# A change to a kernel

A Trainium2 kernel in Tile. Each change is traced through the code before it is run; then its result is given, and at the end why.

## The inputs

From the reference program:

~~~python
kernel_name = 'mk_conv_attn_hybrid_d2_conv_nhwc128_0ae400'
~~~

The reference program's inputs, by name, type and shape:

~~~text
x: float32 [4, 64, 64, 128]
L0_conv_in_proj_w: float32 [512, 128]
L0_conv_conv_w: float32 [256, 4]
L0_conv_conv_b: float32 [256]
L0_conv_x_proj_w: float32 [40, 256]
L0_conv_dt_proj_w: float32 [256, 8]
L0_conv_dt_proj_b: float32 [256]
L0_conv_A_log: float32 [256, 16]
L0_conv_D: float32 [256]
L0_conv_conv_w_b: float32 [256, 4]
L0_conv_conv_b_b: float32 [256]
L0_conv_x_proj_w_b: float32 [40, 256]
L0_conv_dt_proj_w_b: float32 [256, 8]
L0_conv_dt_proj_b_b: float32 [256]
L0_conv_A_log_b: float32 [256, 16]
L0_conv_D_b: float32 [256]
L0_conv_conv_w_s: float32 [256, 4]
L0_conv_conv_b_s: float32 [256]
L0_conv_x_proj_w_s: float32 [40, 256]
L0_conv_dt_proj_w_s: float32 [256, 8]
L0_conv_dt_proj_b_s: float32 [256]
L0_conv_A_log_s: float32 [256, 16]
L0_conv_D_s: float32 [256]
L0_conv_out_proj_w: float32 [128, 256]
L1_attn_rx_theta: float32 [8]
L1_attn_ry_theta: float32 [8]
L1_attn_w_comb: float32 [128, 128]
L1_attn_b_comb: float32 [128]
L1_attn_w1: float32 [512, 8]
L1_attn_b1: float32 [512]
L1_attn_w2: float32 [128, 512]
L1_attn_b2: float32 [128]
L1_attn_g1: float32 [128]
L1_attn_beta1: float32 [128]
L1_attn_g2: float32 [128]
L1_attn_beta2: float32 [128]
L1_ffn_gate_w: float32 [64, 128]
L1_ffn_gate_b: float32 [64]
L1_ffn_weight1: float32 [64, 129, 512]
L1_ffn_weight2: float32 [64, 513, 128]
~~~

## The kernel

This version passes the check below. Parts that the changes do not touch are left out, as marked.

~~~python
from contextlib import ExitStack
from itertools import chain
import math
import numpy as np
import concourse.bacc as bacc
import concourse.bass as bass
import concourse.tile as tile
from concourse import bass_utils, mybir
from concourse.masks import make_identity
F32 = mybir.dt.float32
AF = mybir.ActivationFunctionType
ALU = mybir.AluOpType
PSUM = bass.MemoryType.PSUM
P = 128
C = 128
L = 4096
NT = L // P
DI = 256
NS = 16
R = 8
SLICES = 16
BANKS = 5
ORDERS = {0: (0, 1, 2), 1: (1, 2, 0)}
T = 1024
NC = L // T
# ... lines 26 to 28 left out
H, D, FFN = 16, 8, 512
VW = 9
VJ = 60
QB = 512
# ... lines 33 to 37 left out
E = 64
TOP = 8
GE = 4
# ... lines 41 to 67 left out
PE = "pe"
# ... lines 69 to 71 left out
    more = True
# ... lines 73 to 85 left out
def turned(nc, a, turns, bias=None):
    if bias:
        nc.scalar.activation(turns, a, AF.Identity, scale=1.0 / (2.0 * math.pi), bias=bias[0])
        nc.scalar.activation(turns, turns, AF.Identity, bias=bias[1])
    else:
        nc.vector.tensor_scalar(turns, a, 1.0 / (2.0 * math.pi), ROUND, ALU.mult, ALU.add)
        nc.vector.tensor_scalar_sub(turns, turns, ROUND)
    nc.vector.scalar_tensor_tensor(a, turns, -TWO_PI_HI, a, ALU.mult, ALU.add)
    nc.vector.scalar_tensor_tensor(a, turns, -TWO_PI_LO, a, ALU.mult, ALU.add)
    if bias:
        nc.scalar.activation(a, a, AF.Abs)
    else:
        nc.vector.scalar_tensor_tensor(a, a, -1.0, a, ALU.mult, ALU.max)
# ... lines 99 to 104 left out
        return self.pool.tile([P, 512], F32, tag="bank", name=name)
# ... lines 106 to 112 left out
def scan_weights(nc, const, load, load_ps, ident, in_proj_w, out_proj_w, dirs):
# ... lines 114 to 117 left out
    ps = load_ps.tile([P, 512], F32, tag="ps", name="ps_in")
# ... lines 119 to 123 left out
    ps = load_ps.tile([P, 512], F32, tag="ps", name="ps_out")
# ... lines 125 to 128 left out
    for i, d in enumerate(dirs):
# ... lines 130 to 135 left out
            ps = load_ps.tile([P, 512], F32, tag="ps", name=f"ps_x{i}_{m}")
# ... lines 137 to 146 left out
        ps = load_ps.tile([P, 512], F32, tag="ps", name=f"ps_dt{i}")
# ... lines 148 to 153 left out
        w["D"] = const["all"].tile([P, DI // 32], F32, name=f"D{i}")
# ... lines 155 to 160 left out
            ps = load_ps.tile([P, 512], F32, tag="ps", name=f"ps_cv{i}_{k}")
            for m in range(2):
                cut = load.tile([P, C], F32, tag="cut", name=f"cut{i}_{k}_{m}")
# ... lines 164 to 175 left out
    while 0 not in inputs.normed:
# ... lines 177 to 183 left out
class Inputs:
    def __init__(self, tc, ctx, x, w_z, ws, cols, dram, ident):
        nc = self.nc = tc.nc
        self.x, self.w_z, self.ws, self.cols, self.dram, self.ident = x, w_z, ws, cols, dram, ident
        const = ctx.enter_context(tc.tile_pool(name="i_const", bufs=1))
        self.big = ctx.enter_context(tc.tile_pool(name="i_big", bufs=1))
        self.piece = ctx.enter_context(tc.tile_pool(name="i_piece", bufs=1))
        self.small = ctx.enter_context(tc.tile_pool(name="i_small", bufs=2))
        self.ps = ctx.enter_context(tc.tile_pool(name="i_ps", bufs=BANKS, space=PSUM))
        group = const.tile([P, 32, 4], F32, name="group")
        nc.gpsimd.memset(group, 0.25)
        nc.gpsimd.affine_select(
            out=group, in_=group, compare_op=ALU.is_ge, fill=0.0,
            base=0, pattern=[[-4, 32], [0, 4]], channel_multiplier=1,
        )
        nc.gpsimd.affine_select(
            out=group, in_=group, compare_op=ALU.is_ge, fill=0.0,
            base=3, pattern=[[4, 32], [0, 4]], channel_multiplier=-1,
# ... lines 202 to 204 left out
        self.held = 0
# ... lines 206 to 214 left out
    def pieces(self, images):
        for b in images:
            self.sz[b] = self.dram.tile([DI, L], F32, name=f"d_sz_{b}")
            yield self.norm(b)
            for turn, order in enumerate(orders(b)):
                if order == 2:
                    yield self.slices(b)
                for c in range(NC):
                    yield self.of_chunk(b, order, c)
                    third, at = divmod(turn * NC + c, 3)
# ... lines 225 to 241 left out
        for _ in range(6 if b else 1):
# ... lines 243 to 265 left out
        ps = yield from self.bank(f"gm_{b}")
# ... lines 267 to 273 left out
        ps = yield from self.bank(f"gv_{b}")
# ... lines 275 to 284 left out
    def slices(self, b):
# ... lines 286 to 288 left out
        to = xs[:, 3:].rearrange("p (j i) -> p j i", i=SLICES)
# ... lines 290 to 295 left out
    def gate(self, b, g):
# ... lines 297 to 299 left out
        for m in range(2):
            for i in range(2):
                at = 3 + g * T + i * 512
# ... lines 303 to 315 left out
    def of_chunk(self, b, order, c):
        while b not in self.normed or (order == 2 and b not in self.sliced):
            yield WAIT
        src = self.sliced[b] if order == 2 else self.normed[b]
        nc, w, key = self.nc, self.ws[order], f"{b}_{order}_{c}"
# ... lines 321 to 328 left out
        def reads(k, g):
            at = c * T + g * 512
# ... lines 331 to 351 left out
        for g, cut in enumerate(halves):
# ... lines 353 to 362 left out
        for m in range(2):
            for g, cut in enumerate(halves):
                at = 32 * (2 * m + g)
# ... lines 366 to 390 left out
class Scans:
    AHEAD = 2
    def __init__(self, tc, ctx, ws, ident, bank, dram):
        nc = self.nc = tc.nc
        self.ws, self.bank, self.dram = ws, bank, dram
        const = ctx.enter_context(tc.tile_pool(name="s_const", side="right", bufs=1))
        self.rows = ctx.enter_context(tc.tile_pool(name="s_rows", side="right", bufs=2))
        self.deep = ctx.enter_context(tc.tile_pool(name="s_deep", side="right", bufs=3))
        self.small = ctx.enter_context(tc.tile_pool(name="s_small", side="right", bufs=2))
# ... lines 400 to 407 left out
        self.sums, self.steps, self.stored, self.did = {}, {}, {}, set()
    def of_image(self, b, made, alone=False):
        nc = self.nc
        self.steps[b] = self.stored[b] = 0
        for order in range(1, 3):
# ... lines 413 to 416 left out
        spread, ends, tiles, stores = {}, {}, {}, []
# ... lines 418 to 431 left out
        def load(s):
# ... lines 433 to 437 left out
            at = 8 * (4 * k + j)
# ... lines 439 to 457 left out
        def inputs(s):
# ... lines 459 to 462 left out
            elif j % 2 == 0:
                tiles["du", s] = self.deep.tile([P, T], F32, tag="dB", bufs=3, name=f"dB_{b}_{s}")
            nc.vector.tensor_mul(tiles["du", s], du, spread[order, c, "B", j % 2])
        def step(s):
            order, c, k, j = steps[s]
            at = 4 * k + j
            dA, dB = tiles.pop(("delta", s)), tiles["du", s]
            tag = "dA" if alone and j % 2 else "h"
            h = self.deep.tile([P, T], F32, tag=tag, bufs=2, name=f"h_{b}_{s}")
            first = 0.0 if c == 0 else ends[order, c - 1][:, at : at + 1]
            nc.vector.tensor_tensor_scan(h, dA, dB, first, ALU.mult, ALU.add)
            if c < NC - 1:
                nc.gpsimd.tensor_copy(ends[order, c][:, at : at + 1], h[:, T - 1 :])
# ... lines 476 to 484 left out
            product(s)
        def product(s):
            order, c, k, j = steps[s]
            part, turn = divmod(4 * k + j - 8, 3)
            later = orders(b)[orders(b).index(order) + 1 :]
            chunk = (b, order, c + 1) if c + 1 < NC else (b, later[0], 0) if later else (b + 1, orders(b + 1)[0], 0)
            if part < 0 or turn == 1 or chunk not in made or early(*chunk):
                return
            of, m, at = made[chunk], part // 4, part % 4 * (T // 4)
            cut = slice(m * P, (m + 1) * P), slice(at, at + T // 4)
            if turn == 0:
                for name in ("delta", "u"):
                    t = self.extra.tile([P, T // 4], F32, tag=f"x_{name}", name=f"x_{name}_{b}_{s}")
                    nc.sync.dma_start(out=t, in_=of[name][cut])
                    tiles["x", name] = t
            else:
                t, u = tiles.pop(("x", "delta")), tiles.pop(("x", "u"))
                nc.vector.tensor_mul(t, t, u)
                nc.gpsimd.dma_start(out=of["du"][cut], in_=t)
        def total(s, y):
            order, c, k, j = steps[s]
            hC = tiles.pop(("du", s))
# ... lines 507 to 511 left out
        def out(s, y):
            order, c, k, j = steps[s]
            u = tiles.pop(("u", s - 3))
# ... lines 515 to 520 left out
            nc.vector.scalar_tensor_tensor(into, u, self.ws[order]["D"][:, k : k + 1], y, ALU.mult, ALU.add)
            self.stored[b] += 1
            if alone:
                stores.append(lambda: store(order, c, k, o, nc.sync))
            else:
                store(order, c, k, o, nc.gpsimd)
        def store(order, c, k, o, by):
            if order == 0:
                to = self.sums[b, order, c][32 * k : 32 * k + 32]
                by.dma_start(out=to.rearrange("p (g t) -> g p t", g=4), in_=o)
                return
            to = self.sums[b, order][32 * k : 32 * k + 32]
            for g in range(4):
                rows = o[32 * g : 32 * g + 32]
                if order == 1:
                    end = L - c * T - g * (T // 4)
                    by.dma_start(out=to[:, end - T // 4 : end], in_=rows)
                else:
                    n = T // 4 // SLICES
                    at = (4 * c + g) * n
                    by.dma_start(
                        out=to.rearrange("p (i j) -> p i j", i=SLICES)[:, :, at : at + n],
# ... lines 543 to 545 left out
        def have(s):
            while (b,) + steps[s][:2] not in made:
# ... lines 548 to 551 left out
        if b == 0:
            for w in self.ws:
                nc.scalar.activation(w["A"], w["A"], AF.Exp)
# ... lines 555 to 568 left out
        for s in range(n):
            if s + ahead < n:
                yield from have(s + ahead)
            turn = s % 4 if s >= 4 else None
            if turn == 1:
                while not self.bank.free:
                    self.did.add("wait")
# ... lines 576 to 579 left out
            if s + further < n:
                exp(s + further)
                self.did.add("exp")
            if turn in (1, 2):
                sums(s)
                self.did.add("sum")
            yield
            step(s)
            if turn == 2 and not alone:
                finish(s - 3, y)
            if turn == 0 and alone and s >= 8:
                finish(s - 5, y)
            if turn == 2 and stores:
                stores.pop()()
# ... lines 594 to 597 left out
        while not self.bank.free:
            self.did.add("wait")
# ... lines 600 to 608 left out
class Attention:
    def __init__(self, tc, ctx, w, gate, cols, ident, bank, dram, t1, w_out, scans, sz, x):
        nc = self.nc = tc.nc
        gate_w, gate_b = gate
        self.tc, self.cols, self.ident, self.bank, self.dram, self.t1 = tc, cols, ident, bank, dram, t1
        self.w_out, self.scans, self.sums, self.sz, self.x = w_out, scans, scans.sums, sz, x
        const = ctx.enter_context(tc.tile_pool(name="a_const", bufs=1))
        self.half_pi = column(nc, const, math.pi / 2.0, "a_half_pi")
# ... lines 617 to 620 left out
        self.theta = rows("rx_theta", D)
# ... lines 622 to 624 left out
        self.cos_ry = const.tile([D, 3], F32, name="cos_ry")
# ... lines 626 to 628 left out
        self.w1 = const.tile([D, FFN], F32, name="w1")
# ... lines 630 to 634 left out
        with tc.tile_pool(name="a_load", bufs=1) as load, tc.tile_pool(
            name="a_load_ps", bufs=2, space=PSUM
        ) as load_ps:
            raw = load.tile([P, C], F32, name="raw_comb")
            nc.sync.dma_start(out=raw, in_=w["w_comb"])
            ps = load_ps.tile([P, 512], F32, tag="ps", name="ps_comb")
            nc.tensor.transpose(ps[:, :C], raw, ident)
            nc.vector.tensor_copy(self.w_comb, ps[:, :C])
            raw = load.tile([P, 4, D], F32, name="raw_w1")
            nc.sync.dma_start(out=raw, in_=w["w1"].rearrange("(f p) d -> p f d", p=P))
            ps = load_ps.tile([P, 512], F32, tag="ps", name="ps_w1")
            for f in range(4):
                nc.tensor.transpose(ps[:D, f * P : (f + 1) * P], raw[:, f, :], ident)
            nc.vector.tensor_copy(self.w1, ps[:D])
            raw = load.tile([P, FFN], F32, name="raw_w2")
            nc.sync.dma_start(out=raw, in_=w["w2"])
            ps = load_ps.tile([P, 512], F32, tag="ps", name="ps_w2")
            for f in range(4):
                nc.tensor.transpose(ps[:, f * P : (f + 1) * P], raw[:, f * P : (f + 1) * P], ident)
            nc.vector.tensor_copy(self.w2.rearrange("p f c -> p (f c)"), ps)
            raw = load.tile([E, C], F32, name="raw_gate")
            nc.scalar.dma_start(out=raw, in_=gate_w)
            ps = load_ps.tile([P, 512], F32, tag="ps", name="ps_gate")
            nc.tensor.transpose(ps[:, :E], raw, ident[:E, :E])
            nc.vector.tensor_copy(self.gate, ps[:, :E])
        self.small = ctx.enter_context(tc.tile_pool(name="a_small", bufs=2))
        self.u, self.q, self.v, self.context, self.total, self.t2 = {}, {}, {}, {}, {}, {}
        self.xn, self.logits, self.angled, self.whole, self.closed = {}, {}, {}, {}, {}
        self.lag, self.cut = 0, False
        self.round = column(nc, const, ROUND, "round"), column(nc, const, -ROUND, "minus_round")
    def begin(self, loop):
        tc = self.tc
# ... lines 667 to 673 stand in the diff
        nc, self.ahead = self.nc, ahead
        self.one = ctx.enter_context(self.tc.tile_pool(name=f"a_one{n}", bufs=1))
        self.n, self.hidden = n, 0
        self.values = []
        for i in range(2 if opening else 0):
            v_g = self.one.tile([P, 4, 4, VJ], F32, tag=f"v_g{i}", name=f"v_g{n}_{i}")
            nc.gpsimd.memset(v_g, 0.0)
            heads = v_g[:, :, :, : 4 * VW].rearrange("p j t (k e) -> p j t k e", e=VW)
            for j in range(4):
                nc.gpsimd.memset(heads[:, j, :, :, D], 1.0)
            self.values.append((v_g, [heads[:, j, :, :, :D] for j in range(4)]))
    def piece(self, shape, tag, name):
        return self.one.tile(shape, F32, tag=tag, bufs=self.n, name=name)
    def tokens(self, b, g, angles):
        nc = self.nc
        xin = self.x[b].rearrange("(t p) c -> p t c", p=P)
        to = self.t1[b].rearrange("(t p) c -> p t c", p=P)
        cut, tiles = slice(g * 512, (g + 1) * 512), slice(g * 4, g * 4 + 4)
        c, part = divmod(g, T // 512)
        while self.scans.stored[b] < min(8 * (2 * NC + c + 1) + 2, 8 * 3 * NC):
            yield WAIT
        srcs = [(self.sums[b, 1], cut), (self.sums[b, 2], cut), (self.sums[b, 0, c], slice(part * 512, part * 512 + 512))]
# ... lines 696 to 698 left out
        for m in range(2):
            rows = slice(m * P, (m + 1) * P)
            parts = []
            for i, (src, cols) in enumerate(srcs + [(self.sz[b], cut)]):
# ... lines 703 to 705 left out
                parts.append(t)
# ... lines 707 to 709 left out
            for t, op in zip(parts[1:], (ALU.add, ALU.add, ALU.mult)):
                nc.vector.tensor_tensor(y, y, t, op)
            ys.append(y)
        yield
        for half in range(2):
            ps = yield from self.bank.take(f"out_{b}_{g}_{half}")
            for k in range(2):
                at = slice((2 * half + k) * P, (2 * half + k + 1) * P)
                for m in range(2):
                    nc.tensor.matmul(
                        ps[:, k * P : (k + 1) * P], ys[m][:, at], self.w_out[:, m, :], start=(m == 0), stop=(m == 1)
# ... lines 721 to 725 left out
        nc.gpsimd.dma_start(out=to[:, tiles, :], in_=x_g)
# ... lines 727 to 730 left out
        nc.vector.tensor_tensor(
            a.rearrange("p (h d) -> p h d", d=D), u.rearrange("p t (h d) -> p (t h) d", d=D),
            self.theta.unsqueeze(1).to_broadcast([P, 4 * H, D]), ALU.add,
        )
        yield
        turns = self.piece([P, 4 * H, D], "x1", name=f"turn_{b}_{g}")
        turned(nc, a, turns.rearrange("p h d -> p (h d)"), self.round if self.n == 4 else None)
# ... lines 738 to 743 left out
        for _ in range(n * self.lag):
# ... lines 745 to 760 left out
    def opening(self, b):
        self.u[b] = self.dram.tile([P, NT, C], F32, name=f"d_un_{b}")
        self.v[b] = self.dram.tile([P, 4, NT, VJ], F32, name=f"d_v_{b}")
        self.q[b] = self.dram.tile([H, 6, D, L], F32, name=f"d_q_{b}")
        self.angled[b] = 0
        angles, parts = [], []
        for half in range(2):
            angles.append(self.one.tile([P, 4, 512], F32, tag="h", bufs=self.n - 1, name=f"ang_{b}_{half}"))
            parts.append([self.tokens(b, 4 * half + g, angles[half]) for g in range(4)] + [self.heads(b, half, angles[half])])
            if self.n == 2:
                yield from flow(parts.pop(), 2, 3)
        yield from flow((piece for part in parts for piece in part), self.n, 3)
    def heads(self, b, half, angles):
        while self.angled[b] < 4 * half + 4:
            yield WAIT
        for _ in range(4 if self.n == 2 else 1):
            yield
        self.nc.scalar.activation(angles, angles, AF.Sin, bias=self.half_pi, scale=-1.0)
# ... lines 779 to 781 left out
    def rings(self, b, g, a):
        nc = self.nc
        cut = slice(g * 4, g * 4 + 4)
        a = a.rearrange("p (h d) -> p h d", d=D)
        v_g, values = self.values[g % 2]
        ring = self.piece([P, 4 * H, D], "x1", name=f"ring_{b}_{g}")
        copy = nc.scalar.copy if self.n == 4 else nc.vector.tensor_copy
        copy(ring[:, :, 1], a[:, :, 1])
        for d in range(2, D):
            nc.vector.tensor_mul(ring[:, :, d], ring[:, :, d - 1], a[:, :, d])
        copy(ring[:, :, 0], ring[:, :, D - 1])
        nc.vector.tensor_mul(ring[:, :, 1:], ring[:, :, 1:], a[:, :, 0:1].to_broadcast([P, 4 * H, D - 1]))
        by_j = ring.rearrange("p (t k j) d -> j p t k d", t=4, j=4)
        for j in range(4):
            copy(values[j], by_j[j])
        nc.gpsimd.dma_start(out=self.v[b][:, :, cut, :], in_=v_g)
        high, low = (t.rearrange("p h d -> p (h d)") for t in (a, ring))
        yield
        yield
        ps = yield from self.bank.take(f"qT_{b}_{g}")
        for t in range(4):
            nc.tensor.transpose(ps[:, t * P : (t + 1) * P], low[:, t * P : (t + 1) * P], self.ident)
        yield
        bits = mybir.dt.uint32
        nc.vector.tensor_single_scalar(high.bitcast(bits), ps.bitcast(bits), HIGH, ALU.bitwise_and)
        nc.vector.tensor_sub(low, ps, high)
        self.bank.leave()
        yield
        for x, t in enumerate((high, low, high, low, low, high)):
# ... lines 811 to 817 stand in the diff
        self.total[b] = self.dram.tile([L // QB, H, QB], F32, name=f"d_sum_{b}")
        self.whole[b] = 0
# ... lines 820 to 829 stand in the diff
        def fetch(at):
            if at >= len(chunks):
                return
            j, g = chunks[at]
            if held.get(g) != j:
                held[g] = j
                keys[g] = self.big.tile([P, QB], F32, tag="keys", bufs=10, name=f"key_{b}_{at}")
                halves(keys[g], j, slice(g * QB, (g + 1) * QB), 0)
                weights[g] = self.big.tile([P, 4, VJ], F32, tag="values", bufs=10, name=f"val_{b}_{at}")
                nc.sync.dma_start(out=weights[g], in_=self.v[b][:, j, g * 4 : g * 4 + 4, :])
            keys[f"{at}"], weights[f"{at}"] = keys[g], weights[g]
        def masked(j, qb):
# ... lines 842 to 876 stand in the diff
                for k in range(4):
                    h = 4 * k + j
                    nc.gpsimd.dma_start(
                        out=self.context[b][h * D : h * D + D, cut], in_=av[32 * k : 32 * k + D, :]
                    )
                nc.gpsimd.dma_start(
                    out=self.total[b][qb].rearrange("(k j) t -> j k t", j=4)[j], in_=av[D::32, :]
                )
# ... lines 885 to 906 stand in the diff
        self.whole[b] = L // QB
    def after(self, b, gs=range(L // QB), to=None):
        nc, blocks = self.nc, slice(gs[0], gs[-1] + 1)
        tiles = self.t1[b].rearrange("(t p) c -> p t c", p=P)
        mid = self.dram.tile([P, NT, C], F32, name=f"d_x1_{b}_{gs[0]}")
        share = self.dram.tile([len(gs), H, QB], F32, name=f"d_share_{b}_{gs[0]}")
        if b not in self.t2:
            self.t2[b] = self.dram.tile([P, NT, C], F32, name=f"d_t2_{b}")
            self.xn[b] = self.dram.tile([P, NT, C], F32, name=f"d_xn_{b}")
            self.logits[b] = self.dram.tile([E, L], F32, name=f"d_lg_{b}")
            self.closed[b] = 0
        while self.whole[b] < blocks.stop:
            yield WAIT
        z = self.small.tile([P, NT, D], F32, tag="z", bufs=1, name=f"z_{b}_{gs[0]}")
        def spread(name):
            return self.bc[name].unsqueeze(1).to_broadcast([P, 4, C])
        def flat(t):
            return t.rearrange("p t c -> p (t c)")
        def shares():
# ... lines 926 to 928 left out
            t = self.piece([P, len(gs) * H * QB // P], "p0", name=f"sum_{b}_{gs[0]}")
            nc.sync.dma_start(out=t, in_=rows(self.total[b][blocks]))
# ... lines 931 to 936 left out
        def first(g):
            cut = slice(g * 4, g * 4 + 4)
# ... lines 939 to 943 left out
            nc.sync.dma_start(
                out=part, in_=share[g - gs[0]].unsqueeze(1).to_broadcast([H, D, 512])
# ... lines 946 to 952 left out
            for half in range(2):
                ps = yield from self.bank.take(f"co_{b}_{g}_{half}")
                for k in range(2):
                    at = slice((2 * half + k) * P, (2 * half + k + 1) * P)
                    nc.tensor.matmul(ps[:, k * C : (k + 1) * C], cT[:, at], self.w_comb, start=True, stop=True)
# ... lines 958 to 965 left out
            nc.vector.tensor_copy(z[:, cut, :], u[:, :, :D])
            nc.gpsimd.dma_start(out=mid[:, cut, :], in_=u)
            yield
        def second(g):
            cut = slice(g * 4, g * 4 + 4)
            u = self.piece([P, 4, C], "x1", name=f"x1r_{b}_{g}")
            nc.sync.dma_start(out=u, in_=mid[:, cut, :])
# ... lines 973 to 975 left out
            for k in range(4):
                if k == 2:
                    yield from self.pause()
                nc.tensor.transpose(ps[:D, k * P : (k + 1) * P], z[:, g * 4 + k, :], self.ident)
            yield
            zT = self.piece([D, 512], "p0", name=f"zT_{b}_{g}")
            nc.vector.tensor_scalar_mul(zT, ps[:D], self.cos_ry[:, 2:3])
# ... lines 983 to 986 left out
            while self.hidden == max(1, self.n - 1):
# ... lines 988 to 990 left out
            for f in range(4):
                ps = yield from self.bank.take(f"h_{b}_{g}_{f}")
                for part in range(2):
                    cols = slice(part * QB // 2, (part + 1) * QB // 2)
# ... lines 995 to 998 left out
                if self.n == 2:
                    nc.vector.tensor_scalar(h[:, f, :], ps, self.b1[:, f : f + 1], 0.0, ALU.add, ALU.max)
# ... lines 1001 to 1029 left out
            for k in range(4):
                if k == 2:
                    yield from self.pause()
                nc.tensor.transpose(ps[:, k * P : (k + 1) * P], u[:, k, :], self.ident)
# ... lines 1034 to 1041 left out
            rows = slice(E, 2 * E) if to else slice(0, E)
            for part in range(2):
                cols = slice(part * QB // 2, (part + 1) * QB // 2)
# ... lines 1045 to 1048 left out
            if to:
                for t in to:
# ... lines 1051 to 1058 left out
        def cosines():
            turns = self.small.tile([P, NT, D], F32, tag="zturns", bufs=1, name=f"zturn_{b}_{gs[0]}")
            zs, turns = (t[:, 4 * gs[0] : 4 * blocks.stop, :] for t in (z, turns))
            turned(nc, zs, turns)
            for _ in range(4 if self.n == 2 else 0):
                yield
            nc.scalar.activation(zs, zs, AF.Sin, bias=self.half_pi, scale=-1.0)
# ... lines 1066 to 1068 left out
        yield from flow((first(g) for g in gs), self.n, 8 // self.n)
        yield from cosines()
        yield from flow((second(g) for g in gs), self.n, 32 // self.n)
DEEP = 12
class Experts:
    def __init__(self, tc, ctx, ident, weight1, weight2, block, nb):
        nc = self.nc = tc.nc
        self.tc, self.ident, self.weight1, self.weight2, self.block, self.nb = tc, ident, weight1, weight2, block, nb
        self.const = const = ctx.enter_context(tc.tile_pool(name="e_const", bufs=1, side="right"))
        self.some = ctx.enter_context(tc.tile_pool(name="e_some", bufs=2, side="right"))
# ... lines 1079 to 1082 left out
        self.chosen = [const.tile([P, L], F32, name=f"chosen_{j}") for j in range(nb // 2)]
        self.pooled = const.tile([P, E, 32], F32, name="pooled")
        nc.gpsimd.memset(self.pooled, 0.0)
        self.share = const.tile([P, nb // 2], F32, name="share")
        self.diagonal = const.tile([P, nb // 2, E], F32, name="diagonal")
        self.found, self.ahead, self.rooms = {}, [], 0
    def biases(self):
        nc, bank = self.nc, self.block.bank
# ... lines 1091 to 1093 left out
        cut = self.some.tile([E, 4, P], F32, tag="x", bufs=4, name="bias_cut")
        nc.vector.tensor_copy(cut, raw.rearrange("e (p k) -> e k p", k=4))
        yield
        ps = yield from bank.take("ps_bias")
        for k in range(4):
            nc.tensor.transpose(ps[:, k * E : (k + 1) * E], cut[:, k, :], self.ident[:E, :E])
# ... lines 1100 to 1103 left out
    def search(self, images, blocks):
        nc = self.nc
        rows = slice(images[0] % 2 * E, images[-1] % 2 * E + E)
        prob = self.const.tile([P, L], F32, tag="prob", name=f"prob_{images[0]}")
        best = self.some.tile([P, TOP + QB], F32, tag="best", bufs=1, name=f"best_{images[0]}")
        self.found[images] = rows, prob, best
        while self.block.closed[images[-1]] < blocks:
            yield WAIT
        for b in images:
            own = slice(b % 2 * E, b % 2 * E + E)
            nc.sync.dma_start(out=prob[own, : blocks * QB], in_=self.block.logits[b][:, : blocks * QB])
# ... lines 1115 to 1118 left out
        rows, prob, best = self.found[images]
        return prob[rows, blocks * QB :], best[rows, TOP : TOP + L - blocks * QB]
    def choice(self, images, blocks):
        nc, some, key = self.nc, self.some, images[0]
        rows, prob, best = self.found[images]
        top = some.tile([P, TOP], F32, tag="top", name=f"top_{key}")[rows]
# ... lines 1125 to 1131 left out
        nc.scalar.activation(top, top, AF.Exp, bias=low)
# ... lines 1133 to 1143 left out
        for b in images:
            own = slice(b % 2 * E, b % 2 * E + E)
# ... lines 1146 to 1150 left out
    def pool(self, b, g):
        nc, bank, rows = self.nc, self.block.bank, slice(b % 2 * E, b % 2 * E + E)
# ... lines 1153 to 1155 left out
        ps = yield from bank.take(f"wt_{b}_{g}")
        for i in range(4):
            at = (g * 4 + i) * P
# ... lines 1159 to 1167 left out
        ps = yield from bank.take(f"pool_{b}_{g}")
# ... lines 1169 to 1179 left out
        yield from flow((self.pool(b, g) for b in images for g in range(NT // 4)), 2, 3)
    def weights(self, stream, g, by):
        nc, es = self.nc, slice(g * GE, (g + 1) * GE)
# ... lines 1183 to 1190 left out
    def answer(self, g, w, o_all, pool):
        nc, bank = self.nc, self.block.bank
        w1, w2 = w
        ps = yield from bank.take(f"h_{g}")
# ... lines 1195 to 1203 left out
        ps = yield from bank.take(f"hT_{g}")
        for k in range(4):
            nc.tensor.transpose(ps[:, k * P : (k + 1) * P], raw[:, k, :], self.ident)
        yield
        h = pool.tile([P, 4, GE, 32], F32, tag="h", name=f"hs_{g}")
        nc.vector.tensor_tensor(
            h, ps.rearrange("p (k c b) -> p k c b", k=4, c=GE),
            self.bias_1[:, :, g * GE : (g + 1) * GE].unsqueeze(3).to_broadcast([P, 4, GE, 32]), ALU.add,
# ... lines 1212 to 1215 left out
        ps = yield from bank.take(f"o_{g}")
# ... lines 1217 to 1225 left out
    def room(self, ctx, n, side="left"):
        self.rooms += 1
        return ctx.enter_context(self.tc.tile_pool(name=f"e_stream{self.rooms}", bufs=n, side=side)), n
    def prefetch(self, room, by):
        pool, n = room
        for _ in range(n):
            self.ahead.append((self.weights(pool, len(self.ahead), by), pool))
    def answers(self, ctx, out):
        nc, tc, bank, nb = self.nc, self.tc, self.block.bank, self.nb
        once = ctx.enter_context(tc.tile_pool(name="e_once", bufs=1))
        pool = ctx.enter_context(tc.tile_pool(name="e_pool", bufs=2))
        deep = ctx.enter_context(tc.tile_pool(name="e_deep", bufs=DEEP))
        ng = E // GE
        n = len(self.ahead)
        loaded = {g: w for g, (w, _) in enumerate(self.ahead)}
        tokens = [(b, g) for j in range(nb // 2) for g in range(NT // 4) for b in (2 * j, 2 * j + 1)]
        ts = {}
        def bring(i):
            b, g = tokens[i]
            t = deep.tile([P, 4, C], F32, tag="t", name=f"t_{b}_{g}")
            nc.gpsimd.dma_start(out=t, in_=self.block.t2[b][:, g * 4 : g * 4 + 4, :])
            ts[b, g] = t
        o_all = once.tile([P, ng, C], F32, name="o_all")
        def group(g):
            yield from self.answer(g, loaded.pop(g), o_all, pool)
            if g + n < ng:
                loaded[g + n] = self.weights(self.ahead[g % n][1], g + n, nc.sync)
            elif len(ts) < DEEP:
                bring(len(ts))
        yield from flow((group(g) for g in range(ng)), 2, 4)
        for i in range(len(ts), DEEP):
            bring(i)
        answers = [once.tile([P, C], F32, name=f"answer_{j}") for j in range(nb // 2)]
        by_image = self.block.dram.tile([nb, E, C], F32, name="d_answers")
        for c in range(GE):
            (nc.sync, nc.scalar)[c % 2].dma_start(
                out=by_image.rearrange("b (g c) o -> c b g o", c=GE)[c], in_=o_all[32 * c : 32 * c + nb]
            )
        for j in range(nb // 2):
# ... lines 1265 to 1268 left out
        def scatter(i):
            pair = tokens[i : i + 2]
            banks = []
            for b, g in pair:
                banks.append((yield from bank.take(f"sc_{b}_{g}")))
            for k in range(4):
                for (b, g), ps in zip(pair, banks):
                    rows = slice(b % 2 * E, (b % 2 + 1) * E)
                    at = (g * 4 + k) * P
                    nc.tensor.matmul(
                        ps[:, k * C : (k + 1) * C], self.chosen[b // 2][rows, at : at + P], answers[b // 2][rows],
# ... lines 1280 to 1282 left out
            for (b, g), ps in zip(pair, banks):
                t = ts.pop((b, g))
# ... lines 1285 to 1291 left out
        yield from flow((scatter(i) for i in range(0, len(tokens), 2)), 2, 1)
class Pace:
# ... lines 1294 to 1299 left out
    def run(self, share):
        self.credit += share
        while self.credit >= 1 and not self.done:
            self.step()
    def turn(self, share, free):
        self.credit = min(self.credit + share, 3.0)
        while self.credit >= 1 and not self.done and (free or self.then is not PE):
            free = free and self.then is not PE
            self.step()
    def rest(self):
        while not self.done:
            self.run(1.0)
def tile_kernel(tc, ctx, x, in_proj_w, dirs, out_proj_w, attn, gate, weight1, weight2, out):
    nc = tc.nc
    nb = x.shape[0]
    ctx.enter_context(nc.allow_non_contiguous_dma(reason="small weight columns"))
    dram = ctx.enter_context(tc.tile_pool(name="dram", bufs=1, space=bass.MemoryType.DRAM))
    t1 = [dram.tile([L, C], F32, name=f"t1_{b}") for b in range(nb)]
    const = ctx.enter_context(tc.tile_pool(name="const", bufs=1))
    ident = const.tile([P, P], F32, name="ident")
    make_identity(nc, ident)
    cols = column(nc, const, 1e-5, "eps"), column(nc, const, -0.5, "mhalf")
    all_const = ctx.enter_context(tc.tile_pool(name="w_all", bufs=1))
    ws = []
    scanning = ExitStack()
    scans = Scans(tc, scanning, ws, ident, None, dram)
    with ExitStack() as fill:
        consts = {"all": all_const, "fill": fill.enter_context(tc.tile_pool(name="w_fill", bufs=1))}
        with tc.tile_pool(name="w_load", bufs=2) as load, tc.tile_pool(
            name="w_load_ps", bufs=2, space=PSUM
        ) as load_ps:
            w_z, w_out, made = scan_weights(nc, consts, load, load_ps, ident, in_proj_w, out_proj_w, dirs)
        ws.extend(made)
        inputs = Inputs(tc, fill, x, w_z, ws, cols, dram, ident)
        scans.bank = Bank(fill.enter_context(tc.tile_pool(name="s_bank", bufs=1, space=PSUM)), 1)
        scans.lone = fill.enter_context(tc.tile_pool(name="s_lone", bufs=1))
        scans.ps = fill.enter_context(tc.tile_pool(name="s_ps", bufs=1, space=PSUM))
        with tc.manual_schedule():
            first = Pace(decays(nc, dirs, ws, inputs), scans.of_image(0, inputs.made, True))
            others = Pace(flow(inputs.pieces(range(nb)), 2, 10))
            while not first.done:
# ... lines 1341 to 1343 left out
    bank = scans.bank = Bank(ctx.enter_context(tc.tile_pool(name="bank", bufs=1, space=PSUM)), 1)
    block = Attention(tc, ctx, attn, gate, cols, ident, bank, dram, t1, w_out, scans, inputs.sz, x)
    following = Pace(*(scans.of_image(b, inputs.made) for b in range(1, nb)))
    with ExitStack() as wide:
        block.pieces_of(wide, 4, 6)
        block.bank = Bank(wide.enter_context(tc.tile_pool(name="o_bank", bufs=6, space=PSUM)), 6)
        with tc.manual_schedule():
            opens = Pace(block.opening(0))
            while not opens.done:
                opens.run(1.0)
                following.run(0.15)
    block.bank = bank
    loop = ExitStack()
    block.begin(loop)
    scans.extra = loop.enter_context(tc.tile_pool(name="s_extra", bufs=1))
    with tc.manual_schedule():
        last = Pace()
        n = 3 * NC * NB
        for b in range(nb - 1):
            opens = Pace(block.opening(b + 1))
            def beside(i):
                left = 2.1 * (n + 1 - scans.steps.get(b + 1, 0))
                block.lag = 2 if left > 0.0 else 0
                scans.did.clear()
                following.run(min(1.3, max(0.5, left / max(1, 890 - i))))
                other = opens if last.done else last
# ... lines 1370 to 1377 left out
            block.loop(b, beside)
            while not last.done or not opens.done:
                ready = scans.steps.get(b + 1, 0) > n
                if not last.done or ready:
                    (opens if last.done else last).run(1.0)
                following.run(0.5 if ready else 1.0)
            last = Pace(block.after(b))
        following.rest()
    block.lag = 0
    scanning.close()
    experts = Experts(tc, ctx, ident, weight1, weight2, block, nb)
    experts.prefetch(experts.room(ctx, 1, "right"), nc.gpsimd)
    blocks = L // QB
    pairs = [(b, b + 1) for b in range(0, nb - 2, 2)] + [(nb - 2,), (nb - 1,)]
    with tc.manual_schedule():
        last = Pace(
            last.parts, experts.biases(),
            *(
                part for images in pairs[:-1]
                for part in (experts.search(images, blocks), experts.choice(images, blocks), experts.gather(images))
            ),
# ... lines 1399 to 1405 stand in the diff
    with ExitStack() as end:
        block.bank = Bank(end.enter_context(tc.tile_pool(name="end_ps", bufs=7, space=PSUM)), 7)
        with tc.manual_schedule():
            room = experts.room(end, 3)
            with ExitStack() as pieces:
                block.pieces_of(pieces, 1, opening=False)
                closing = block.after(nb - 1, range(blocks - 1, blocks), experts.rest(pairs[-1], blocks - 1))
                for i, _ in enumerate(closing):
                    if i == 2:
                        experts.prefetch(room, nc.scalar)
            experts.prefetch(experts.room(end, 1), nc.scalar)
            for _ in experts.choice(pairs[-1], blocks - 1):
                pass
            for _ in experts.gather(pairs[-1]):
                pass
            for _ in experts.answers(end, out):
                pass
MAMBA = ("conv_w", "conv_b", "x_proj_w", "dt_proj_w", "dt_proj_b", "A_log", "D")
# ... lines 1424 to 1432 left out
def kernel(**inputs):
    nc = bacc.Bacc("TRN2", target_bir_lowering=False, num_devices=1)
    arrays, w = {}, {}
    for name, a in inputs.items():
        a = np.ascontiguousarray(a)
        arrays[f"in_{name}_dram"] = a
        w[name] = nc.dram_tensor(
            f"in_{name}_dram", a.shape, mybir.dt.from_np(a.dtype), kind="ExternalInput"
        ).ap()
    shape = inputs["x"].shape
    out = nc.dram_tensor("out_0_dram", shape, F32, kind="ExternalOutput").ap()
# ... lines 1444 to 1447 left out
~~~

## The check

Each version is built for the chip and then run in the instruction-level simulator with its race detector on. The run must end, and the outputs must be finite and agree with the reference within bounds. A version can fail by a data race, a semaphore race, a deadlock, NaN or inf, wrong values, a read of memory that it has not written, or a refusal by the build. The simulator fills memory that was never written with NaN and refuses most reads of bytes that still belong to an earlier tile. Tile gives a tile its slot at its first write; tiles of one tag take their slots in the order in which the code first writes them, while other ready work may be reordered; a deadlock over slots is found when the kernel is built. The race detector takes semaphore waits and drains, with what follows from them, as order. Queue order serves between TensorE's matmuls and transposes, except in the row-tile case below; on another engine it does not order a compute instruction's write after an earlier compute instruction's read, whatever the distance. It also counts as data races, when nothing orders them, two engines on one PSUM bank and 32-partition quadrant, reads included; two matmuls from different row tiles of one tiling mode into one bank and quadrant; and two Pool instructions in which different Q7 cores both read or both write the same 16 partitions, the cores being counted from each operand's start partition. A wait on an engine's compute instruction covers its earlier compute instructions. Most reads of SBUF or PSUM bytes last written under another tensor's name are refused, padding included.

## Change 1, to the kernel above

~~~diff
--- before.py
+++ after.py
@@ -667,7 +667,7 @@
         self.pieces_of(loop, 2)
         self.big = loop.enter_context(tc.tile_pool(name="a_big", bufs=1))
         self.mid = loop.enter_context(tc.tile_pool(name="a_mid", bufs=2))
-        self.exps = loop.enter_context(tc.tile_pool(name="a_exps", bufs=4))
+        self.exps = loop.enter_context(tc.tile_pool(name="a_exps", bufs=5))
         self.ps_s = loop.enter_context(tc.tile_pool(name="a_ps_s", bufs=3, space=PSUM))
         self.ps_o = loop.enter_context(tc.tile_pool(name="a_ps_o", bufs=1, space=PSUM))
     def pieces_of(self, ctx, n, ahead=2, opening=True):
@@ -811,7 +811,7 @@
             nc.sync.dma_start(out=self.q[b][:, x, :, g * 512 : (g + 1) * 512], in_=t)
             if x % 3 == 2:
                 yield
-    def loop(self, b, beside, by_block=False):
+    def loop(self, b, beside, by_block=False, mirror=False):
         nc = self.nc
         self.cut = by_block
         self.context[b] = self.dram.tile([P, L], F32, name=f"d_ctx_{b}")
@@ -820,10 +820,18 @@
         turns = [(j, qb) for j in range(4) for qb in range(L // QB)]
         if by_block:
             turns.sort(key=lambda turn: turn[1])
-        rounds = [(j, qb, kc) for j, qb in turns for kc in range(NT)]
         queries, keys, weights, es, accs, later = {}, {}, {}, {}, {}, {}
-        chunks = [(j, g) for j, _ in turns for g in range(NT // 4)]
-        held = {}
+        rounds, chunks, held, mirrors = [], [], {}, []
+        for j, qb in turns:
+            order = [qb] + [g for g in range(NT // 4) if g != qb] if mirror else range(NT // 4)
+            base = len(chunks)
+            chunks += [(j, g) for g in order]
+            turn = [(j, qb, base + x // 4, x % 4) for x in range(NT)]
+            if mirror:
+                own, turn = [(j, qb, base, kind) for kind in ("top", "odd", "even")], turn[4:]
+                turn = own[:1] + turn[:9] + own[1:2] + turn[9:18] + own[2:] + turn[18:]
+            rounds += turn
+        per = len(rounds) // len(turns)
         def halves(to, j, cut, first):
             src = self.q[b].rearrange("(k j) x d t -> j k (x d) t", j=4)[j]
             nc.sync.dma_start(out=to, in_=src[:, first * D : (first + 4) * D, cut])
@@ -842,35 +850,80 @@
             t = self.mid.tile([P, QB], F32, tag="qm", name=f"qm_{b}_{j}_{qb}")
             halves(t, j, slice(qb * QB, (qb + 1) * QB), 2)
             queries[j, qb] = t
+        def product(to, at, kind, k, cut):
+            rows = slice(32 * k, 32 * k + 32)
+            key = keys[f"{at}"][rows, kind * P : kind * P + P]
+            nc.tensor.matmul(
+                to, key.bitcast(F32R), queries[rounds[self.at][:2]][rows, cut].bitcast(F32R), start=True, stop=True,
+            )
         def scores(i):
-            j, qb, kc = rounds[i]
-            es[i] = []
-            cut = slice(kc % 4 * P, kc % 4 * P + P)
-            for pair in range(2):
+            j, qb, at, kind = rounds[i]
+            self.at, es[i] = i, []
+            for pair in range(1 if kind == "even" else 2):
                 s_ps = self.ps_s.tile([P, 2, QB], F32, tag="s", name=f"s_{b}_{i}_{pair}")
-                for k in range(2):
-                    at = 32 * (2 * pair + k)
-                    rows = slice(at, at + 32)
-                    nc.tensor.matmul(
-                        s_ps[:, k, :], keys[f"{i // 4}"][rows, cut].bitcast(F32R), queries[j, qb][rows, :].bitcast(F32R),
-                        start=True, stop=True,
-                    )
+                if kind == "even":
+                    for k in range(4):
+                        product(s_ps[:, k // 2, k % 2 * 256 : k % 2 * 256 + 256], at, 2, k, slice(256, 512))
+                else:
+                    for k in range(2):
+                        if kind == "odd":
+                            product(s_ps[:, k, :384], at, 1, 2 * pair + k, slice(128, 512))
+                            product(s_ps[:, k, 384:], at, 3, 2 * pair + k, slice(384, 512))
+                        else:
+                            product(s_ps[:, k, :], at, 0 if kind == "top" else kind, 2 * pair + k, slice(0, 512))
                 e = self.exps.tile([P, 2, QB], F32, tag="e", name=f"e_{b}_{i}_{pair}")
                 nc.scalar.activation(e, s_ps, AF.Exp, scale=1.0 / math.sqrt(D))
                 es[i].append(e)
+        def add(j, qb, at, kc, k, cut, e, start=False, stop=False):
+            v = weights[f"{at}"][:, kc, :]
+            nc.tensor.matmul(
+                accs[j, qb][32 * k : 32 * k + 32, cut], v[:, k * VW : k * VW + 32], e, start=start, stop=stop,
+            )
         def values(i):
-            j, qb, kc = rounds[i]
-            if kc == 0:
+            j, qb, at, kind = rounds[i]
+            if i % per == 0:
                 accs[j, qb] = self.ps_o.tile([P, QB], F32, tag="acc", name=f"acc_{b}_{j}_{qb}")
-            v = weights[f"{i // 4}"][:, kc % 4, :]
             for k in range(4):
-                nc.tensor.matmul(
-                    accs[j, qb][32 * k : 32 * k + 32, :], v[:, k * VW : k * VW + 32],
-                    es[i][k // 2][:, k % 2, :], start=(kc == 0), stop=(kc == NT - 1),
-                )
-            del es[i]
+                if kind == "even":
+                    add(j, qb, at, 2, k, slice(256, 512), es[i][0][:, k // 2, k % 2 * 256 : k % 2 * 256 + 256])
+                elif kind == "odd":
+                    add(j, qb, at, 1, k, slice(128, 512), es[i][k // 2][:, k % 2, :384])
+                else:
+                    kc = 0 if kind == "top" else kind
+                    add(j, qb, at, kc, k, slice(0, 512), es[i][k // 2][:, k % 2, :], i % per == 0, i % per == per - 1)
+            if kind == "odd":
+                for k in range(4):
+                    add(j, qb, at, 3, k, slice(384, 512), es[i][k // 2][:, k % 2, 384:])
+            if kind == "top":
+                turned(i, [(0, 1), (0, 2)])
+                mirrors.append((i, [(0, 3)]))
+            elif kind == "odd":
+                turned(i, [(1, 2), (1, 3)])
+            elif kind == "even":
+                turned(i, [(2, 3)])
+            if i not in (m[0] for m in mirrors):
+                del es[i]
+        def block_of(i, r, c, k):
+            if r == 2:
+                return es[i][0][:, k // 2, k % 2 * 256 + 128 : k % 2 * 256 + 256]
+            return es[i][k // 2][:, k % 2, (c - r) * P : (c - r) * P + P]
+        def turned(i, blocks):
+            j, qb, at, _ = rounds[i]
+            n = len(blocks)
+            ps = self.ps_s.tile([P, 2, QB], F32, tag="s", name=f"t_{b}_{i}_{blocks[0][1]}")
+            for x, (r, c) in enumerate(blocks):
+                for k in range(4):
+                    nc.tensor.transpose(ps[:, x, k * P : k * P + P], block_of(i, r, c, k), self.ident)
+            m = self.mid.tile([P, 2, 4, P], F32, tag="mirror", bufs=1, name=f"m_{b}_{i}_{blocks[0][1]}")
+            nc.vector.tensor_copy(m[:, :n].rearrange("p x k t -> p x (k t)"), ps[:, :n])
+            def added():
+                for x, (r, c) in enumerate(blocks):
+                    for k in range(4):
+                        add(j, qb, at, c, k, slice(r * P, r * P + P), m[:, x, k, :])
+            waiting.append(added)
+        waiting = []
         def sums(j, qb, i):
-            av = self.mid.tile([P, QB], F32, tag="av", name=f"av_{b}_{j}_{qb}")
+            av = self.mid.tile([P, QB], F32, tag="av", bufs=1, name=f"av_{b}_{j}_{qb}")
             (nc.vector.tensor_copy if by_block else nc.scalar.copy)(av, accs.pop((j, qb)))
             cut = slice(qb * QB, (qb + 1) * QB)
             def store():
@@ -885,22 +938,30 @@
                 if by_block and j == 3:
                     self.whole[b] = qb + 1
             later[i + 3] = store
-        masked(0, 0)
+        masked(*turns[0])
         for at in range(3):
             fetch(at)
         scores(0)
-        for i, (j, qb, kc) in enumerate(rounds):
-            if i % 4 == 0:
-                fetch(i // 4 + 3)
+        seen = -1
+        for i, (j, qb, at, kind) in enumerate(rounds):
+            if at > seen:
+                seen = at
+                fetch(at + 3)
             if i + 1 < len(rounds):
                 scores(i + 1)
-            if kc == NT - 12 and i + 12 < len(rounds):
+            if i % per == per - 12 and i + 12 < len(rounds):
                 masked(*rounds[i + 12][:2])
             if i in later:
                 later.pop(i)()
+            while waiting:
+                waiting.pop()()
+            for of, blocks in mirrors:
+                turned(of, blocks)
+                del es[of]
+            mirrors.clear()
             beside(i)
             values(i)
-            if kc == NT - 1:
+            if i % per == per - 1:
                 sums(j, qb, i)
         for i in sorted(later):
             later[i]()
@@ -1399,7 +1460,7 @@
             block.after(nb - 1, range(0, 4)), block.after(nb - 1, range(4, 6)), block.after(nb - 1, range(6, blocks - 1)),
             experts.search(pairs[-1], blocks - 1),
         )
-        block.loop(nb - 1, lambda i: last.turn(1.5, i % 3 > 0 or i > 830), True)
+        block.loop(nb - 1, lambda i: last.turn(1.55, i % 3 > 0 or i > 804), True, True)
         last.rest()
         block.cut = False
     loop.close()
~~~

### Trace

1. The diff, hunk by hunk.
- Hunk 1: pool `a_exps` (SBUF, tag `e`) goes from 4 to 5 slots of [128, 2, 512] fp32.
- Hunk 2: `loop` gains the argument `mirror`.
- Hunk 3: `rounds` become `(j, qb, at, kind)`. With `mirror` the own key block comes first and is handled by three rounds "top", "odd", "even". New names: `mirrors`, `per`.
- Hunk 4: new `product`, `add`, `block_of`, a local `turned`, `waiting`. They add matmuls into parts of `s_ps` (PSUM tag `s`, 3 slots of 2 banks), transposes into tag `s`, and an SBUF tile `mirror` (bufs=1). Tag `av` drops to bufs=1.
- Hunk 5: the main loop uses `per` and `seen`, and drains `waiting` and `mirrors`.
- Hunk 6: the last image calls `loop(..., True, True)` with new pacing constants.

2. Images 0 to nb-2, `mirror=False`. `turn = [(j, qb, base + x // 4, x % 4)]` gives `at = i // 4` and `kind = kc % 4`, with `per = 1024 / 32 = 32`. `product` uses `rows = 32*k` with k = `2 * pair + k`, so it writes `s_ps[:, k, :]` as before. `add` has `start` at `i % 32 == 0` and `stop` at 31. This path issues the same instructions as the old one.

3. Round count with `mirror`. `turn[4:]` has 28 rounds, plus 3 own rounds: `per = 31`, 992 rounds. Positions: 0 is top, 1 to 9 normal, 10 odd, 11 to 19 normal, 20 even, 21 to 30 normal. The last position is normal, so `stop` falls on a full-width `add`. `at > seen` fires once per new chunk, since odd and even reuse `base`, which is below `seen`.

4. Does the `keys` ring (bufs=10) hold the own chunk until position 20? With `by_block`, j changes each turn, so every chunk is fetched anew. At position 20 `seen` is base+5 (positions 18 and 19 are x = 20, 21), so the fetch has reached base+8. Nine tiles, base to base+8, have been fetched against ten slots. The delayed add at position 21 reads `weights[base]` after `fetch(base + 8)`: x = 22 gives base+5 again. The ring holds.

5. Row tile and bank of each score matmul. The Trainium skill, "TensorE: Matmul & The Clock Gate", states that a matmul's row tile comes from the partition where its operands start in SBUF. In `product`, `rows = slice(32 * k, 32 * k + 32)` slices both `keys` and `queries`, so k = 0..3 are four row tiles with K = 32. The tile `s_ps` is [128, 2, 512] fp32, so index 0 of the middle axis is one 2 KiB bank and index 1 the next.
- Normal and top: pair 0 puts row tile 0 in bank 0 and row tile 1 in bank 1. Pair 1 uses another tile. One row tile per bank.
- Odd: `s_ps[:, k, :384]` and `s_ps[:, k, 384:]` both use `2 * pair + k`, so both come from one row tile into one bank. Queue order serves there. The second `start=True` clears written-bits only, nothing accumulates afterwards, and all 512 columns are written before the `Exp`.

6. The even round. The line is `product(s_ps[:, k // 2, k % 2 * 256 : k % 2 * 256 + 256], at, 2, k, slice(256, 512))` for k in 0..3.
- k=0: rows 0 to 31, bank 0, columns 0 to 255.
- k=1: rows 32 to 63, bank 0, columns 256 to 511.
- k=2: rows 64 to 95, bank 1, columns 0 to 255.
- k=3: rows 96 to 127, bank 1, columns 256 to 511.
The stationary `key` is [32, 128], so each output covers all 128 partitions and all four quadrants. Thus k=0 and k=1 write one bank and the same quadrants from different row tiles, and so do k=2 and k=3.

7. Does anything order k=0 against k=1? They are adjacent on TensorE, with no instruction between them in `scores`. Neither reads what the other writes, and their columns are disjoint. Tile gives two TensorE instructions in one tile's bank queue order only. The waits of k=1 concern the DMAs into `keys` and `queries` and the release of the slot, none of them on k=0. The Trainium skill, "PSUM — Partial Sum Buffer", states that different row tiles may not reach one bank at the same time and that software has to synchronise them. The check counts exactly this pair as a data race. It first occurs at `scores(20)` of the last image, issued at i = 19, and again in every turn.

8. Does the build refuse earlier, over space? `exps` grows by 2·512·4 = 4096 bytes per partition. `av` drops from two slots to one, saving 2048. `mirror` adds 2·4·128·4 = 4096. The net growth is 6144 bytes. The other pools are left out, so the total cannot be formed. PSUM pools are unchanged: `turned` takes tag `s` at the same shape.

9. Does a slot cycle form on tag `e`? At i=1, `scores(2)` is written before `turned(0, [(0, 3)])`, so es[0], es[1] and es[2] would be six tiles against five slots. On TensorE the order is: score matmuls of round 2, the waiting adds, the transposes of block (0,3), `values(1)`. The second `Exp` of round 2 needs the slot of es[0][0], freed by those transposes. They need an `s` slot. The sequence of `s` tiles is s0a, s0b, s1a, s1b, t0, s2a, s2b, t03. t03 needs one of t0, s2a, s2b released. t0 is released by its VectorE copy, whose `mirror` slot is free at that time. The transposes run, and the `Exp` follows. No cycle at this place.

10. Tag `mirror`, bufs=1. The copy for block (0,3) waits on the adds of the first `added`, which `while waiting` issues before the second `turned`. Odd and even adds are drained one round later. Each `m` is read before the next is written.

11. Accumulation and values. Top starts `accs` over all 512 columns per quadrant; all later adds lack `start` and add. The adds take [128, 32] weights from partition 0, with column tiles in different quadrants. Direct blocks of the 4×4 grid: key 0 with queries 0 to 3, key 1 with 1 to 3, key 2 with 2 and 3, key 3 with 3. The mirrors supply (1,0), (2,0), (3,0), (2,1), (3,1), (3,2). All sixteen appear once. `block_of(i, 1, 2, k)` takes columns 128 to 255 of the odd tile, which are queries 256 to 383, as needed. The symmetry rests on the six planes `(high, low, high, low, low, high)`: keys take planes 0 to 3 and queries 2 to 5, giving hh + ll + hl + lh, which is symmetric.

12. The transposes read 128 partitions and the copy reads `ps[:, :n]` only, which the transposes wrote fully. `av` with one slot is stored three rounds after `sums`, long before the next `sums` 31 rounds on.

13. Weighing. The pair of step 7 is present on every schedule once the last image reaches round 20. A refusal over the 6144 bytes of step 8 would come earlier but cannot be shown from the printed lines. The slot checks of steps 4, 9 and 10 close. The forecast is a data race between the even-round matmuls of row tiles 0 and 1 in one bank of `s_ps`.

Verdict before the run: it fails with a data race (chance of passing: 7 in 100).

### Result

The version failed with a data race.

~~~text
PsumBankConflict: PSUM bank conflict (core 0): PE WRITE(s_3_20_0_79313) and the earlier PE WRITE(s_3_20_0_79313) both use PSUM bank 1, partitions 0-31, and nothing orders them: the earlier instruction is PE instruction #33327 and engine PE is only synchronized with PE instructions through #33314. PSUM collision: two Tensor Engine matmuls from different row tiles (stationary operands at SBUF partitions 0 and 32, tiling mode 32x128) write the same PSUM bank quadrant (partitions 0-127 and 0-127) without ordering. The PE array runs different row tiles of one tiling mode concurrently; on trn2 this is NRT error 1004 (PSUM_COLLISION) at 4 or more fp32 columns per matmul and silently wrong sums at 1-2 columns.
Prior Instruction I-79314 :  PE Matmult out=[dt.float32@s_3_20_0_79313_set:[[1024, 128], [1, 256]]] in=[dt.float32r@qm_3_0_0_78850_set+256:[[512, 32], [1, 256]], dt.float32r@key_3_0_78852_set+256:[[512, 32], [1, 128]]] start_tensor_calc=True stop_tensor_calc=True tile_size=(32, 128) tile_position=(0, 0) 
Current Instruction I-79315 :  PE Matmult out=[dt.float32@s_3_20_0_79313_set+256:[[1024, 128], [1, 256]]] in=[dt.float32r@qm_3_0_0_78850_set+16640:[[512, 32], [1, 256]], dt.float32r@key_3_0_78852_set+16640:[[512, 32], [1, 128]]] start_tensor_calc=True stop_tensor_calc=True tile_size=(32, 128) tile_position=(32, 0) 
~~~

## Trying a fix

Step 7 found it. I-79314 and I-79315 are k=0 and k=1 of the even round in `s_3_20_0`: SBUF partitions 0 and 32, output offsets 0 and 256, one bank, no wait. k=2 and k=3 repeat it. Each row tile needs a bank of its own.

~~~diff
--- before.py
+++ after.py
@@ -860,9 +860,10 @@
             j, qb, at, kind = rounds[i]
             self.at, es[i] = i, []
-            for pair in range(1 if kind == "even" else 2):
+            width = QB // 2 if kind == "even" else QB
+            for pair in range(2):
                 s_ps = self.ps_s.tile([P, 2, QB], F32, tag="s", name=f"s_{b}_{i}_{pair}")
                 if kind == "even":
-                    for k in range(4):
-                        product(s_ps[:, k // 2, k % 2 * 256 : k % 2 * 256 + 256], at, 2, k, slice(256, 512))
+                    for k in range(2):
+                        product(s_ps[:, k, :width], at, 2, 2 * pair + k, slice(256, 512))
                 else:
                     for k in range(2):
@@ -873,5 +874,5 @@
                             product(s_ps[:, k, :], at, 0 if kind == "top" else kind, 2 * pair + k, slice(0, 512))
                 e = self.exps.tile([P, 2, QB], F32, tag="e", name=f"e_{b}_{i}_{pair}")
-                nc.scalar.activation(e, s_ps, AF.Exp, scale=1.0 / math.sqrt(D))
+                nc.scalar.activation(e[:, :, :width], s_ps[:, :, :width], AF.Exp, scale=1.0 / math.sqrt(D))
                 es[i].append(e)
         def add(j, qb, at, kc, k, cut, e, start=False, stop=False):
@@ -886,5 +887,5 @@
             for k in range(4):
                 if kind == "even":
-                    add(j, qb, at, 2, k, slice(256, 512), es[i][0][:, k // 2, k % 2 * 256 : k % 2 * 256 + 256])
+                    add(j, qb, at, 2, k, slice(256, 512), es[i][k // 2][:, k % 2, :256])
                 elif kind == "odd":
                     add(j, qb, at, 1, k, slice(128, 512), es[i][k // 2][:, k % 2, :384])
@@ -905,6 +906,4 @@
                 del es[i]
         def block_of(i, r, c, k):
-            if r == 2:
-                return es[i][0][:, k // 2, k % 2 * 256 + 128 : k % 2 * 256 + 256]
             return es[i][k // 2][:, k % 2, (c - r) * P : (c - r) * P + P]
         def turned(i, blocks):
~~~

Four row tiles now fill four banks in two `s` tiles, and `Exp` and its readers touch only the 256 written columns. For block (2,3), `(c - r) * P` gives columns 128 to 255. Pools keep their sizes. Even now holds two `e` tiles, as odd does, so at most four of five slots are live there. A later fault that the stopped run hid, in values or in the tail, is the main risk; a pass is likely. Chance of passing: 85 in 100.

The patched version passed the check.

The run confirms that the patched version passes; it was not run on a chip. The patch cures the fault: within each `s` tile of the even round no two row tiles share a bank, and no wait is added between the matmuls. It gives up the even round's packing into one `s` tile and one `e` tile, so that round issues two `Exp` instructions; the mirrored blocks stay. The same slip stands at no other printed place. No run tested a hunk alone.

## Why change 1 failed

The rule comes from the Trainium skill, "PSUM — Partial Sum Buffer": different row tiles may not access one bank at the same time, and software must synchronise them. Before the change each row tile had its own bank through `s_ps[:, k, :]`, with two k per tile.

A chip would be harmed too: the page reports error 1004 from 4 fp32 columns upward, and these matmuls write 256 (not run on a chip).

The trace in hindsight. Steps 6 and 7 decided it, and they hold: the pair and the place, `scores(20)` of the last image, are those of the message. Step 8 rested on left-out pools; the build accepted the 6144 bytes (4096 − 2048 + 4096). Step 7's claim that no wait of k=1 covers k=0 leaned on builder behaviour, and the message confirms it. The build found no slot deadlock, which bears out steps 4, 9 and 10. The patched version keeps the mirrored blocks of step 11, and its values pass in the simulator. The trace named no second fault, and the run showed none.

To carry over. When a change packs several small-K matmul outputs into one PSUM tile, list each matmul's operand start partition beside its output bank and quadrants. Two row tiles of one tiling mode in one bank and quadrant collide even on disjoint columns unless a wait or an explicit drain separates them.
